# A change to a kernel

A Trainium2 kernel in raw Bass. Each change is traced through the code before it is run; then its result is given, and at the end why.

## The inputs

From the reference program:

~~~python
kernel_name = 'mk_macaron_d2_jaxref_r8_72b3ab'
~~~

The reference program's inputs, by name, type and shape:

~~~text
L0_attn_x: float32 [2, 1024, 256]
L0_attn_Wk: float32 [256, 256]
L0_attn_Wv: float32 [256, 256]
L0_attn_Wo: float32 [256, 256]
L0_attn_ln_gamma: float32 [256]
L0_attn_ln_beta: float32 [256]
L0_ffn_w_gate_router: float32 [8, 256]
L0_ffn_w_gate_proj: float32 [8, 96, 256]
L0_ffn_w_up_proj: float32 [8, 96, 256]
L0_ffn_w_down_proj: float32 [8, 256, 96]
L1_attn_wq_a: float32 [256, 64]
L1_attn_q_a_norm_w: float32 [64]
L1_attn_wq_b: float32 [64, 2048]
L1_attn_wkv_a: float32 [256, 128]
L1_attn_kv_a_norm_w: float32 [64]
L1_attn_wkv_b: float32 [64, 2048]
L1_attn_wo: float32 [1024, 256]
L1_ffn_gate_w: float32 [64, 256]
L1_ffn_w_gate: float32 [64, 176, 256]
L1_ffn_w_up: float32 [64, 176, 256]
L1_ffn_w_down: float32 [64, 256, 176]
L1_ffn_sh_gate: float32 [352, 256]
L1_ffn_sh_up: float32 [352, 256]
L1_ffn_sh_down: float32 [256, 352]
~~~

## The kernel

This version passes the check below. Parts that the changes do not touch are left out, as marked.

~~~python
from contextlib import ExitStack
import concourse.bass as bass
import numpy as np
# ... lines 4 to 9 stand in the diff
ACT = mybir.ActivationFunctionType
AX = mybir.AxisListType.X
P = 128
BATCH, SEQ, D = 2, 1024, 256
TOKENS = BATCH * SEQ
TILES = TOKENS // P
DK = D // P
GT = 4
GROUPS = TILES // GT
GW = GT * P
# ... lines 20 to 24 left out
HG = 8
# ... lines 26 to 34 left out
SHARED = [(0, 128), (128, 128), (256, 96)]
NH, NOPE, ROPE, RANK, VD = 16, 64, 64, 64, 64
SM_SCALE = (NOPE + ROPE) ** -0.5
KT_TILES = SEQ // P
class Steps:
    def __init__(self, eng, sem, base=0):
        self.eng, self.sem, self.base, self.n = eng, sem, base, 0
    def then(self, ins, apart=None):
        ins.then_inc(self.sem, 1)
        self.n += 1
        if apart is None:
            self.eng.wait_ge(self.sem, self.base + self.n)
        else:
            wait_apart(self.eng, self.sem, self.base + self.n, apart)
def wait_apart(eng, sem, value, core):
    eng.wait_ge(sem, value)
# ... lines 51 to 61 left out
class Core:
    def __init__(self, nc, ctx, io):
        self.nc, self.ctx, self.io = nc, ctx, io
        sb = lambda name, shape, dt=F32: ctx.enter_context(nc.sbuf_tensor(name, shape, dt))
        self.X = sb("X", [P, TILES, D])
        self.ident = sb("ident", [P, P])
        self.eps = sb("eps", [P, 2])
        self.unused = sb("unused", [1, 1])
        self.zero = sb("zero", [P, CT * D])
        self.slots_x = nc.dram_tensor("slots_x", [SLOTS, D], F32).ap()
        self.slots_y = nc.dram_tensor("slots_y", [SLOTS, D], F32).ap()
        self.cleared = ctx.enter_context(nc.semaphore("cleared"))
# ... lines 74 to 81 left out
        def sem(name):
            own.append(self.nc.alloc_semaphore(f"{prefix}_{name}"))
            return own[-1]
        ctx.callback(over)
        return sem
class Norm:
    BANKS = (6, 7)
    def __init__(self, core, ctx, name, sem, src, scale=None, shift=None, keep_xt=True):
        nc = core.nc
        self.core, self.src, self.scale, self.shift, self.keep_xt = core, src, scale, shift, keep_xt
        sb = lambda n, shape, dt=F32: ctx.enter_context(nc.sbuf_tensor(f"{name}_{n}", shape, dt))
# ... lines 93 to 104 left out
        self.turned = sem("xn_turned")
# ... lines 106 to 135 left out
    def scalar_copies(self, act, g, xg_free=None):
# ... lines 137 to 139 left out
        def copy(dst, k):
            if self.scale is None:
                return act.copy(dst, self.core.bank[self.BANKS[k]][:, :])
            return act.activation(dst, self.core.bank[self.BANKS[k]][:, :], ACT.Identity,
                                  bias=self.shift[:, k:k + 1], scale=self.scale[:, k:k + 1])
# ... lines 145 to 153 left out
def load_stage(core):
    nc, io = core.nc, core.io
    with ExitStack() as ctx:
        loaded = core.semaphores(ctx, "load")("loaded")
        block = ctx.enter_context(nc.Block())
        @block.sync
        def _(sp):
            x = io["x"].rearrange("(t p) d -> p t d", p=P)
            for q in range(4):
                sp.dma_start(core.X[:, 4 * q:4 * q + 4, :], x[:, 4 * q:4 * q + 4, :]).then_inc(loaded, 16)
            sp.dma_start(core.ident[:, :], io["ident"]).then_inc(loaded, 16)
            sp.wait_ge(loaded, 80)
        @block.vector
        def _(dve):
            dve.memset(core.zero[:, :], 0.0)
            dve.memset(core.eps[:, 0:1], LN_EPS)
            dve.memset(core.eps[:, 1:2], RMS_EPS)
# ... lines 171 to 178 left out
        block = ctx.enter_context(nc.Block())
        @block.sync
        def _(sp):
            out = core.io["out"].rearrange("(t p) d -> p t d", p=P)
            for q in range(4):
                sp.dma_start(out[:, 4 * q:4 * q + 4, :], core.X[:, 4 * q:4 * q + 4, :]).then_inc(stored, 16)
            sp.wait_ge(stored, 64)
def small_moe_stage(core, name, clear=False):
    nc, io, X, B = core.nc, core.io, core.X, core.bank
    ROUTE = 10
    with ExitStack() as ctx:
        sb = lambda n, shape, dt=F32: ctx.enter_context(nc.sbuf_tensor(f"{name}_{n}", shape, dt))
        sem = core.semaphores(ctx, f"{name}")
# ... lines 192 to 203 left out
        total = sb("total", [P, GT, 1])
        prob = sb("prob", [P, GT, 2])
        hot = sb("hot", [P, 2, GT, E0])
        weight = sb("weight", [P, GT, E0])
# ... lines 208 to 213 left out
        exp_done = sem("exp_done")
# ... lines 215 to 219 left out
        block = ctx.enter_context(nc.Block())
        @block.sync
        def _(sp):
            for dst, src in ((w_router, "l0_router"), (w_gate, "l0_gate"), (w_up, "l0_up"),
                             (w_down, "l0_down"), (iota, "iota8")):
                sp.dma_start(dst[:], io[src]).then_inc(weights_in, 16)
            if clear:
                clear_slots(core, sp)
# ... lines 228 to 336 left out
        keys = ctx.enter_context(core.nc.sbuf_tensor("keys", [P, H0 // HG, TOKENS], F32))
# ... lines 338 to 344 left out
    nc, io, B = core.nc, core.io, core.bank
    with ExitStack() as ctx:
        sb = lambda n, shape, dt=F32: ctx.enter_context(nc.sbuf_tensor(f"ttt_{n}", shape, dt))
        sem = core.semaphores(ctx, "ttt")
        norm = Norm(core, ctx, "ttt", sem, core.X)
        w_k = sb("w_k", [P, DK, D])
        w_k_rot = sb("w_k_rot", [P, DK, D])
        w_v = sb("w_v", [P, DK, D])
        cos = sb("cos", [P, TOKENS])
        sin = sb("sin", [P, TOKENS])
        turned_part = sb("turned_part", [P, 2, GW])
        values = sb("values", [P, GT, D])
# ... lines 357 to 363 left out
        block = ctx.enter_context(nc.Block())
        @block.sync
        def _(sp):
            for dst, src in ((w_k, "ttt_k"), (w_k_rot, "ttt_k_rot"), (w_v, "ttt_v"), (cos, "cos_a"), (sin, "sin_a")):
                sp.dma_start(dst[:], io[src]).then_inc(weights_in, 16)
            sp.sem_inc(values_out, 16)
            out = v_dram.rearrange("(t p) d -> p t d", p=P)
            with sp.Fori(0, GROUPS) as g:
                sp.wait_ge(values_read, g + 2)
                sp.dma_start(out[:, bass.ds(GT * g, GT), :], values[:, :, :]).then_inc(values_out, 16)
            sp.wait_ge(values_out, 16 * GROUPS + 16)
# ... lines 375 to 435 left out
    nc, io, B = core.nc, core.io, core.bank
    with ExitStack() as ctx:
        sb = lambda n, shape, dt=F32: ctx.enter_context(nc.sbuf_tensor(f"scan_{n}", shape, dt))
        sem = core.semaphores(ctx, "scan")
# ... lines 440 to 444 left out
        loaded = sem("loaded")
        spread = sem("spread")
        turned = sem("turned")
# ... lines 448 to 453 left out
        block = ctx.enter_context(nc.Block())
# ... lines 455 to 521 left out
        def _(act):
            def step(t, par, final):
                act.wait_ge(turned, t + 1)
                act.activation(k_tm[:, par, :, :], B[2 + par][:, :].rearrange("p (b k) -> p b k", k=P),
                               ACT.Copy, scale=-STEP_SCALE).then_inc(k_tm_done, 1)
            over_pairs(act, STEPS0, step)
def ttt_output(core, z_dram):
    nc, io, X, B = core.nc, core.io, core.X, core.bank
    with ExitStack() as ctx:
        sb = lambda n, shape, dt=F32: ctx.enter_context(nc.sbuf_tensor(f"tout_{n}", shape, dt))
        sem = core.semaphores(ctx, "tout")
# ... lines 533 to 537 left out
        loaded = sem("loaded")
        out_mm = sem("out_mm")
        added = sem("added")
        block = ctx.enter_context(nc.Block())
        @block.sync
        def _(sp):
            sp.dma_start(z[:, :, :], z_dram.rearrange("(t p) d -> p t d", p=P)).then_inc(loaded, 16)
            for dst, src in ((w_o, "ttt_o"), (gamma, "ttt_gamma"), (beta, "ttt_beta")):
                sp.dma_start(dst[:], io[src]).then_inc(loaded, 16)
# ... lines 547 to 563 left out
        def _(act):
            def group(g, last_group):
                if not last_group:
                    norm.scalar_std(act, g + 1)
                    norm.scalar_copies(act, g + 1, [(out_mm, g + 1)])
            norm.scalar_std(act, 0)
            act.wait_ge(loaded, 64)
            norm.scalar_copies(act, 0)
            over_groups(act, group)
# ... lines 573 to 589 left out
        weight = ctx.enter_context(nc.sbuf_tensor(f"{name}_weight", [P, TILES, K1], F32))
# ... lines 591 to 595 left out
    nc, io, X, B = core.nc, core.io, core.X, core.bank
# ... lines 597 to 601 left out
        sb = lambda n, shape, dt=F32: ctx.enter_context(nc.sbuf_tensor(f"{name}_r_{n}", shape, dt))
        sem = core.semaphores(ctx, f"{name}_r")
# ... lines 604 to 610 left out
        earlier = sb("earlier", [P, P], BF16)
        ones = sb("ones", [P, P], BF16)
        score = sb("score", [P, GT, E1])
        top = sb("top", [P, GT, 1])
        total = sb("total", [P, GT, 1])
        inverse = sb("inverse", [P, GT, 1])
# ... lines 617 to 622 left out
        before = sb("before", [P, E1])
# ... lines 624 to 635 left out
        exp_done = sem("exp_done")
        place_mm = sem("place_mm")
        slots_done = sem("slots_done")
        begun = sem("begun")
# ... lines 640 to 646 left out
        block = ctx.enter_context(nc.Block())
        @block.sync
        def _(sp):
            for dst, src in ((w_router, "l1_router"), (w_gate, "sh_gate"), (w_up, "sh_up"), (iota, "iota64"),
                             (earlier_f, "earlier")):
                sp.dma_start(dst[:], io[src]).then_inc(weights_in, 16)
            for c, (at, n) in enumerate(SHARED):
                sp.dma_start(w_down[0:n, c, :], io["sh_down"][at:at + n, :]).then_inc(weights_in, 16)
# ... lines 655 to 814 left out
def big_moe_experts(core, name):
    nc, io, B = core.nc, core.io, core.bank
    with ExitStack() as ctx:
        sb = lambda n, shape, dt=F32: ctx.enter_context(nc.sbuf_tensor(f"{name}_e_{n}", shape, dt))
        sem = core.semaphores(ctx, f"{name}_e")
# ... lines 820 to 829 left out
        loaded = [sem(f"loaded{i}") for i in range(2)]
        turned = sem("turned")
# ... lines 832 to 841 left out
        block = ctx.enter_context(nc.Block())
# ... lines 843 to 845 left out
        def _(sp):
            def load(e, par, again):
# ... lines 848 to 853 left out
                rows = io["l1_down"].rearrange("e f d -> f e d")
# ... lines 855 to 927 left out
        def _(dve):
# ... lines 929 to 942 left out
            dve.sem_inc(y_dve, 1)
            dve.sem_inc(hidden_done, 1)
# ... lines 945 to 950 left out
def big_moe_combine(core, name, weight, slot):
    nc, X = core.nc, core.X
    with ExitStack() as ctx:
        sb = lambda n, shape, dt=F32: ctx.enter_context(nc.sbuf_tensor(f"{name}_c_{n}", shape, dt))
        sem = core.semaphores(ctx, f"{name}_c")
        at = [sb(f"at{i}", [P, K1], U32) for i in range(2)]
        rows = [sb(f"rows{i}", [P, K1, D]) for i in range(2)]
        begun = sem("begun")
        picked = sem("picked")
        gathered = [sem(f"gathered{i}") for i in range(2)]
        summed = sem("summed")
        block = ctx.enter_context(nc.Block())
        @block.gpsimd
        def _(pool):
            def tile(t, par, left, nth):
                pool.wait_ge(picked, t + 1)
                pool.sem_inc(begun, 1)
                for k in range(K1):
                    pool.indirect_dma_start(out=rows[par][:, k, :], out_offset=None, in_=core.slots_y,
                                            in_offset=bass.IndirectOffsetOnAxis(ap=at[par][:, k:k + 1], axis=0),
                                            bounds_check=SLOTS - 1, oob_is_err=False).then_inc(gathered[par], 16)
            with pool.Fori(0, TILES // 2) as i:
                tile(2 * i, 0, 0, i + 1)
                tile(2 * i + 1, 1, 0, i + 1)
        @block.vector
        def _(dve):
            def pick(t, par):
                dve.tensor_copy(at[par][:, :], slot[:, t, :]).then_inc(picked, 1)
            def tile(t, par, left, nth):
                dve.wait_ge(gathered[par], 16 * K1 * nth)
                for k in range(K1):
                    dve.wait_ge(summed, K1 * t + k + 1)
                    dve.scalar_tensor_tensor(X[:, t, :], rows[par][:, k, :], weight[:, t, k:k + 1], X[:, t, :],
                                             ALU.mult, ALU.add).then_inc(summed, 1)
                if not left:
                    dve.wait_ge(summed, K1 * t + K1 + 1)
                    pick(t + 2, par)
            dve.memset(rows[0][:, :, :], 0.0)
            dve.memset(rows[1][:, :, :], 0.0).then_inc(summed, 1)
            dve.wait_ge(summed, 1)
# ... lines 991 to 994 left out
                tile(2 * i + 1, 1, 0, i + 1)
            tile(TILES - 2, 0, 2, TILES // 2)
# ... lines 997 to 1016 stand in the diff
        norm = Norm(core, ctx, "mlap", sem, X, keep_xt=False)
        w_a = sb("w_a", [P, DK, W])
        norm_w = sb("norm_w", [P, 2 * RANK])
        cos = sb("cos", [P, TILES, ROPE])
        sin = sb("sin", [P, TILES, ROPE])
        proj = sb("proj", [P, GT, W])
        square = sb("square", [P, GT, 2 * RANK])
        mean_sq = sb("mean_sq", [P, GT, 2])
# ... lines 1025 to 1031 stand in the diff
        proj_mm = sem("proj_mm")
# ... lines 1033 to 1039 stand in the diff
        def _(sp):
            for dst, src in ((w_a, "mla_a"), (norm_w, "mla_norms"), (cos, "cos_k"), (sin, "sin_k")):
                sp.dma_start(dst[:], io[src]).then_inc(weights_in, 16)
        @block.tensor
        def _(pe):
            def group(g, last_group):
                pe.wait_ge(norm.xg_done, g + 1)
                pe.wait_ge(chain, CHAIN * g + 1)
# ... lines 1048 to 1055 left out
                pe.wait_ge(chain, CHAIN * g + CHAIN + 1)
                pe.wait_ge(copied, g + 1)
# ... lines 1058 to 1061 left out
                last.then_inc(turned, 1)
            pe.sem_inc(turned, 1)
# ... lines 1064 to 1067 left out
        def _(act):
            def group(g, last_group):
# ... lines 1070 to 1072 left out
                act.wait_ge(chain, CHAIN * g + 4)
                act.activation(rms[:, :, :], mean_sq[:, :, :], ACT.Sqrt, bias=core.eps[:, 1:2],
# ... lines 1075 to 1092 stand in the diff
            def group(g, last_group):
                if not last_group:
                    norm.vector(dve, g + 1, [(norm.turned, g + 1)])
                s = Steps(dve, chain, CHAIN * g + 1)
                rows = bass.ds(GT * g, GT)
# ... lines 1098 to 1105 left out
                dve.wait_ge(turned, g + 1)
                dve.wait_ge(kept, g + 1)
                half = ROPE // 2
# ... lines 1109 to 1116 left out
                s.then(dve.reciprocal(inverse[:, :, :], rms[:, :, :]))
                s.then(dve.tensor_tensor(scaled[:, :, :].rearrange("p j (n r) -> p j n r", r=RANK),
# ... lines 1119 to 1128 stand in the diff
def mla_absorb(core, q_weight, q_swapped, o_weight):
    nc, io, B = core.nc, core.io, core.bank
# ... lines 1131 to 1155 stand in the diff
                rows = slice(0, RANK) if h % 2 == 0 else slice(RANK, 2 * RANK)
                last = pe.matmul(B[2 + h // 4][rows, (h // 2 % 2) * D:(h // 2 % 2 + 1) * D], w_v[:, h, :], w_o[:, h, :],
                                 start=True, stop=True)
# ... lines 1159 to 1209 stand in the diff
        out_act = sem("out_act")
        out_dve = sem("out_dve")
        out_mm = sem("out_mm")
        added = sem("added")
        block = ctx.enter_context(nc.Block())
        def over_blocks(eng, body):
            with eng.Fori(0, BATCH) as b:
# ... lines 1217 to 1301 stand in the diff
                    for c in range(NKT):
                        last = pe.transpose(B[4 + c // 4][:, (c % 4) * P:(c % 4 + 1) * P],
                                            heads[:, j, c * P:(c + 1) * P], core.ident[:, :])
                    last.then_inc(out_turned, 1)
# ... lines 1306 to 1359 stand in the diff
                dve.tensor_reduce(top[:, j % 2:j % 2 + 1], core.scores[j % 2][:, :], AX, ALU.max).then_inc(top_done, 1)
# ... lines 1361 to 1403 stand in the diff
def macaron(nc, io):
    with ExitStack() as ctx:
        core = Core(nc, ctx, io)
        load_stage(core)
        for stage in STAGES:
            stage(core)
        store_stage(core)
def rope_tables():
# ... lines 1412 to 1415 left out
    two = lambda a, b: np.concatenate([a, b], axis=1)
# ... lines 1417 to 1426 left out
    msc = (0.1 * 0.707 * np.log(factor) + 1.0) / 1.0
    cos1, sin1 = (np.cos(fr) * msc).astype(np.float32), (np.sin(fr) * msc).astype(np.float32)
# ... lines 1429 to 1435 stand in the diff
    rows = lambda w: w.reshape(DK, P, *w.shape[1:]).swapaxes(0, 1)
    half = DH0 // 2
# ... lines 1438 to 1459 left out
    swapped = np.roll(apart, ROPE // 2)
    wkv = i["L1_attn_wkv_a"]
    a["mla_a"] = rows(np.concatenate([i["L1_attn_wq_a"], wkv[:, :RANK], wkv[:, RANK:][:, apart]], axis=1))
# ... lines 1463 to 1469 stand in the diff
    a["mla_v"] = kv[:, :, NOPE:].transpose(2, 1, 0)
    a["mla_o"] = i["L1_attn_wo"].reshape(NH, VD, D).transpose(1, 0, 2)
# ... lines 1472 to 1479 left out
def kernel(**inputs):
# ... lines 1481 to 1484 left out
    io = {n.removeprefix("in_"): nc.dram_tensor(n, a.shape, mybir.dt.from_np(a.dtype), kind="ExternalInput").ap()
          for n, a in arrays.items()}
    io["out"] = nc.dram_tensor("out", (TOKENS, D), F32, kind="ExternalOutput").ap()
# ... lines 1488 to 1490 left out
~~~

## The check

Each version is built for the chip and then run in the instruction-level simulator with its race detector on. The run must end, and the outputs must be finite and agree with the reference within bounds. A version can fail by a data race, a semaphore race, a deadlock, NaN or inf, wrong values, a read of memory that it has not written, or a refusal by the build. The simulator fills memory that was never written with NaN and refuses most reads of bytes that still belong to an earlier tile.

## Change 1, to the kernel above

~~~diff
--- before.py
+++ after.py
@@ -4,6 +4,7 @@
 from concourse import mybir
 from concourse.alu_op_type import AluOpType as ALU
 F32 = mybir.dt.float32
+F32R = mybir.dt.float32r
 BF16 = mybir.dt.bfloat16
 U32 = mybir.dt.uint32
 I32 = mybir.dt.int32
@@ -997,20 +998,21 @@
             tile(TILES - 1, 1, 1, TILES // 2)
 def mla_stage(core):
     with ExitStack() as ctx:
-        sb = lambda n, shape: ctx.enter_context(core.nc.sbuf_tensor(f"mla_{n}", shape, F32))
-        latent = sb("latent", [P, TILES, RANK])
-        keys = sb("keys", [P, TOKENS])
+        sb = lambda n, shape, dt=F32R: ctx.enter_context(core.nc.sbuf_tensor(f"mla_{n}", shape, dt))
+        latent = sb("latent", [P, TILES, 2 * RANK])
+        keys_hi = sb("keys_hi", [P, TOKENS])
+        keys_lo = sb("keys_lo", [P, TOKENS])
         q_latent = sb("q_latent", [P, TOKENS])
-        q_weight = sb("q_weight", [RANK, NH, RANK + ROPE])
-        q_swapped = sb("q_swapped", [RANK, NH, ROPE])
-        o_weight = sb("o_weight", [P, NH // 2, D])
-        mla_project(core, latent, keys, q_latent)
+        q_weight = [sb(f"q_weight{i}", [P, NH, RANK + ROPE]) for i in range(2)]
+        q_swapped = [sb(f"q_swapped{i}", [P, NH, ROPE]) for i in range(2)]
+        o_weight = sb("o_weight", [P, NH // 2, D], F32)
+        mla_project(core, latent, keys_hi, keys_lo, q_latent)
         mla_absorb(core, q_weight, q_swapped, o_weight)
-        mla_attend(core, latent, keys, q_latent, q_weight, q_swapped, o_weight)
-def mla_project(core, latent, keys, q_latent):
+        mla_attend(core, latent, keys_hi, keys_lo, q_latent, q_weight, q_swapped, o_weight)
+def mla_project(core, latent, keys_hi, keys_lo, q_latent):
     nc, io, X, B = core.nc, core.io, core.X, core.bank
     W = 2 * RANK + ROPE
-    CHAIN = 7
+    CHAIN = 9
     with ExitStack() as ctx:
         sb = lambda n, shape, dt=F32: ctx.enter_context(nc.sbuf_tensor(f"mlap_{n}", shape, dt))
         sem = core.semaphores(ctx, "mlap")
@@ -1025,7 +1027,8 @@
         rms = sb("rms", [P, GT, 2])
         inverse = sb("inverse", [P, GT, 2])
         scaled = sb("scaled", [P, GT, 2 * RANK])
-        q_n = sb("q_n", [P, GT, P])
+        q_f = sb("q_f", [P, GT, RANK])
+        q_n = sb("q_n", [P, GT, 2 * RANK])
         k_n = sb("k_n", [P, GT, RANK + ROPE])
         crossed = sb("crossed", [P, GT, ROPE])
         weights_in = sem("weights_in")
@@ -1033,7 +1036,10 @@
         chain = sem("chain")
         rms_done = sem("rms_done")
         turned = sem("turned")
+        keys_copied = sem("keys_copied")
         copied = sem("copied")
+        begun = sem("begun")
+        kept_hi = sem("kept_hi")
         kept = sem("kept")
         block = ctx.enter_context(nc.Block())
         @block.sync
@@ -1075,18 +1081,22 @@
                                scale=1.0 / RANK).then_inc(rms_done, 1)
                 act.wait_ge(turned, g + 2)
                 act.copy(q_latent[:, bass.ds(GW * g, GW)], B[2][:, :])
-                act.copy(keys[:, bass.ds(GW * g, GW)], B[3][:, :]).then_inc(copied, 1)
-            act.sem_inc(copied, 1)
+                act.copy(keys_hi[:, bass.ds(GW * g, GW)], B[3][:, :]).then_inc(keys_copied, 1)
             norm.scalar_std(act, 0)
             norm.scalar_copies(act, 0)
             over_groups(act, group)
-            act.wait_ge(copied, GROUPS + 1)
         @block.gpsimd
         def _(pool):
             pool.sem_inc(kept, 1)
             with pool.Fori(0, GROUPS) as g:
                 pool.wait_ge(chain, CHAIN * g + CHAIN + 1)
-                pool.tensor_copy(latent[:, bass.ds(GT * g, GT), :], k_n[:, :, 0:RANK]).then_inc(kept, 1)
+                pool.sem_inc(begun, 1)
+                rows = bass.ds(GT * g, GT)
+                pool.tensor_copy(latent[:, rows, 0:RANK], k_n[:, :, 0:RANK]).then_inc(kept_hi, 1)
+                pool.wait_ge(kept_hi, g + 1)
+                pool.sem_inc(begun, 1)
+                pool.tensor_tensor(latent[:, rows, RANK:], k_n[:, :, 0:RANK], latent[:, rows, 0:RANK].bitcast(F32),
+                                   ALU.subtract).then_inc(kept, 1)
             pool.wait_ge(kept, GROUPS + 1)
         @block.vector
         def _(dve):
@@ -1119,10 +1129,17 @@
                                          proj[:, :, 0:2 * RANK].rearrange("p j (n r) -> p j n r", r=RANK),
                                          inverse[:, :, :].unsqueeze(3).to_broadcast([P, GT, 2, RANK]), ALU.mult))
                 wide = lambda w: w.unsqueeze(1).to_broadcast([P, GT, RANK])
-                dve.tensor_tensor(q_n[:, :, 0:RANK], scaled[:, :, 0:RANK], wide(norm_w[:, 0:RANK]), ALU.mult)
-                s.then(dve.tensor_tensor(k_n[:, :, 0:RANK], scaled[:, :, RANK:], wide(norm_w[:, RANK:]), ALU.mult))
+                dve.tensor_tensor(k_n[:, :, 0:RANK], scaled[:, :, RANK:], wide(norm_w[:, RANK:]), ALU.mult)
+                s.then(dve.tensor_tensor(q_f[:, :, :], scaled[:, :, 0:RANK], wide(norm_w[:, 0:RANK]), ALU.mult))
+                s.then(dve.tensor_copy(q_n[:, :, 0:RANK].bitcast(F32R), q_f[:, :, :]))
+                s.then(dve.tensor_tensor(q_n[:, :, RANK:].bitcast(F32R), q_f[:, :, :], q_n[:, :, 0:RANK], ALU.subtract))
                 assert s.n == CHAIN
-            dve.memset(q_n[:, :, :], 0.0).then_inc(chain, 1)
+                dve.wait_ge(keys_copied, g + 1)
+                at = bass.ds(GW * g, GW)
+                dve.tensor_tensor(keys_lo[:, at], B[3][:, :], keys_hi[:, at].bitcast(F32), ALU.subtract
+                                  ).then_inc(copied, 1)
+            dve.sem_inc(chain, 1)
+            dve.sem_inc(copied, 1)
             norm.vector(dve, 0)
             dve.wait_ge(weights_in, 64)
             over_groups(dve, group)
@@ -1131,25 +1148,29 @@
     with ExitStack() as ctx:
         sb = lambda n, shape, dt=F32: ctx.enter_context(nc.sbuf_tensor(f"mlab_{n}", shape, dt))
         sem = core.semaphores(ctx, "mlab")
-        w_q = sb("w_q", [NOPE, NH, RANK])
+        w_q = sb("w_q", [NOPE, NH, 2 * RANK])
         w_k = sb("w_k", [NOPE, NH, RANK])
         w_v = sb("w_v", [VD, NH, RANK])
         w_o = sb("w_o", [VD, NH, D])
+        weight = sb("weight", [P, NH, RANK + ROPE])
+        swapped = sb("swapped", [P, NH, ROPE])
         loaded = sem("loaded")
         q_mm = sem("q_mm")
         o_mm = sem("o_mm")
+        whole = sem("whole")
+        hi_done = sem("hi_done")
         block = ctx.enter_context(nc.Block())
         @block.sync
         def _(sp):
             for dst, src in ((w_q[:], "mla_q_nope"), (w_k[:], "mla_k"), (w_v[:], "mla_v"), (w_o[:], "mla_o"),
-                             (q_weight[:, :, RANK:], "mla_q_pe"), (q_swapped[:], "mla_q_pe_swapped")):
+                             (weight[0:RANK, :, RANK:], "mla_q_pe"), (weight[RANK:, :, RANK:], "mla_q_pe"),
+                             (swapped[0:RANK], "mla_q_pe_swapped"), (swapped[RANK:], "mla_q_pe_swapped")):
                 sp.dma_start(dst, io[src]).then_inc(loaded, 16)
-            sp.wait_ge(loaded, 96)
         @block.tensor
         def _(pe):
-            pe.wait_ge(loaded, 96)
+            pe.wait_ge(loaded, 128)
             for h in range(NH):
-                last = pe.matmul(B[h // 8][0:RANK, (h % 8) * RANK:(h % 8 + 1) * RANK], w_q[:, h, :], w_k[:, h, :],
+                last = pe.matmul(B[h // 8][:, (h % 8) * RANK:(h % 8 + 1) * RANK], w_q[:, h, :], w_k[:, h, :],
                                  start=True, stop=True)
             last.then_inc(q_mm, 1)
             for h in range(NH):
@@ -1159,51 +1180,74 @@
             last.then_inc(o_mm, 1)
         @block.vector
         def _(dve):
+            dve.wait_ge(loaded, 128)
             dve.wait_ge(q_mm, 1)
             for q in range(2):
-                dve.tensor_copy(q_weight[:, 8 * q:8 * q + 8, 0:RANK],
-                                B[q][0:RANK, :].rearrange("r (h c) -> r h c", c=RANK))
+                last = dve.tensor_copy(weight[:, 8 * q:8 * q + 8, 0:RANK],
+                                       B[q][:, :].rearrange("r (h c) -> r h c", c=RANK))
+            last.then_inc(whole, 1)
+            dve.wait_ge(whole, 1)
+            dve.tensor_copy(q_weight[0][:], weight[:])
+            dve.tensor_copy(q_swapped[0][:], swapped[:]).then_inc(hi_done, 1)
+            dve.wait_ge(hi_done, 1)
+            dve.tensor_tensor(q_weight[1][:], weight[:], q_weight[0][:].bitcast(F32), ALU.subtract)
+            dve.tensor_tensor(q_swapped[1][:], swapped[:], q_swapped[0][:].bitcast(F32), ALU.subtract)
         @block.scalar
         def _(act):
             act.wait_ge(o_mm, 1)
             for q in range(4):
                 act.copy(o_weight[:, 2 * q:2 * q + 2, :], B[2 + q][:, :].rearrange("p (h d) -> p h d", d=D))
-def mla_attend(core, latent, keys, q_latent, q_weight, q_swapped, o_weight):
+def mla_attend(core, latent, keys_hi, keys_lo, q_latent, q_weight, q_swapped, o_weight):
     nc, io, X, B = core.nc, core.io, core.X, core.bank
-    UB_ = GT * NH
     NKT = SEQ // P
+    LAST = NH - 1
+    SHARES = [(0, 3), (3, 6), (6, 8)]
+    ROTATE = 3
     with ExitStack() as ctx:
         sb = lambda n, shape, dt=F32: ctx.enter_context(nc.sbuf_tensor(f"att_{n}", shape, dt))
         sem = core.semaphores(ctx, "att")
         cos = sb("cos", [P, SEQ])
         sin = sb("sin", [P, SEQ])
-        q_w = [sb(f"q_w{i}", [P, RANK + ROPE]) for i in range(2)]
-        q_s = [sb(f"q_s{i}", [P, RANK + ROPE]) for i in range(2)]
+        q_w = [[sb(f"q_w{i}{k}", [P, RANK + ROPE], F32R) for k in range(2)] for i in range(2)]
+        q_s = [[sb(f"q_s{i}{k}", [P, RANK + ROPE], F32R) for k in range(2)] for i in range(2)]
+        values = sb("values", [P, NKT, 2 * RANK], F32R)
         crossed = sb("crossed", [P, GW])
-        query = [sb(f"query{i}", [P, GW]) for i in range(2)]
+        raw = sb("raw", [P, GW])
+        query_hi = [sb(f"query_hi{i}", [P, GW], F32R) for i in range(2)]
+        query_lo = [sb(f"query_lo{i}", [P, GW], F32R) for i in range(2)]
         top = sb("top", [P, 2])
         bias = sb("bias", [P, 2])
-        total = sb("total", [P, 2])
-        inverse = sb("inverse", [P, 2])
+        total = sb("total", [P, NH, GT])
+        inverse = sb("inverse", [P, GT])
         probs = [sb(f"probs{i}", [P, SEQ]) for i in range(2)]
-        turned_probs = sb("turned_probs", [P, NKT, P])
+        turned_hi = [sb(f"turned_hi{i}", [P, NKT, GW], F32R) for i in range(2)]
+        turned_lo = [sb(f"turned_lo{i}", [P, NKT, GW], F32R) for i in range(2)]
+        average = sb("average", [P, GW])
+        summed = sb("summed", [P, GT, RANK])
         heads = sb("heads", [P, GT, NH * RANK])
+        turned_heads = sb("turned_heads", [P, NKT, P])
         loaded = sem("loaded")
         zeroed = sem("zeroed")
+        begun = sem("begun")
+        values_done = sem("values_done")
         q_w_done = sem("q_w_done")
         cross_mm = sem("cross_mm")
-        cross_done = sem("cross_done")
+        cross_read = sem("cross_read")
         query_mm = sem("query_mm")
-        query_part = sem("query_part")
+        query_read = sem("query_read")
+        rotating = sem("rotating")
         query_done = sem("query_done")
         score_mm = sem("score_mm")
         top_done = sem("top_done")
         bias_done = sem("bias_done")
         exp_done = sem("exp_done")
-        turned = sem("turned")
-        turn_act = sem("turn_act")
-        turn_dve = sem("turn_dve")
+        turned = [sem(f"turned{q}") for q in range(2)]
+        hi_done = [sem(f"hi_done{q}") for q in range(2)]
+        lo_done = [sem(f"lo_done{q}") for q in range(2)]
         average_mm = sem("average_mm")
+        average_read = sem("average_read")
+        back_mm = sem("back_mm")
+        sum_done = sem("sum_done")
         inverse_done = sem("inverse_done")
         heads_done = sem("heads_done")
         out_turned = sem("out_turned")
@@ -1217,85 +1261,100 @@
                 with eng.Fori(0, 2) as half:
                     body(2 * b + half, b, half)
         def over_heads(eng, n, body):
-            with eng.Fori(0, NH // 2 - 1) as i:
-                body(2 * i, NH * n + 2 * i, 0, False)
-                body(2 * i + 1, NH * n + 2 * i + 1, 1, False)
-            body(NH - 2, NH * n + NH - 2, 0, False)
-            body(NH - 1, NH * n + NH - 1, 1, True)
+            for h in (0, 1):
+                body(h, NH * n + h, h, h)
+            with eng.Fori(0, NH // 2 - 2) as i:
+                body(2 * i + 2, NH * n + 2 * i + 2, 0, None)
+                body(2 * i + 3, NH * n + 2 * i + 3, 1, None)
+            for h in (LAST - 1, LAST):
+                body(h, NH * n + h, h % 2, h)
         @block.sync
         def _(sp):
             sp.dma_start(cos[:, :], io["cos_q"]).then_inc(loaded, 16)
             sp.dma_start(sin[:, :], io["sin_q"]).then_inc(loaded, 16)
-        @block.gpsimd
-        def _(pool):
-            for buffer in (*q_w, *q_s):
-                last = pool.memset(buffer[:, :], 0.0)
-            last.then_inc(zeroed, 1)
-            pool.wait_ge(zeroed, 1)
-            with pool.Fori(0, BATCH * 2) as n:
-                def head(h, hh, par):
-                    pool.wait_ge(query_mm, hh + 1)
-                    pool.tensor_copy(q_w[par][0:RANK, :], q_weight[:, h, :])
-                    pool.tensor_copy(q_s[par][0:RANK, RANK:], q_swapped[:, h, :]).then_inc(q_w_done, 1)
-                with pool.Fori(0, NH // 2) as i:
-                    head(2 * i, NH * n + 2 * i, 0)
-                    head(2 * i + 1, NH * n + 2 * i + 1, 1)
         @block.tensor
         def _(pe):
             def cross(n, hh, par):
                 pe.wait_ge(q_w_done, hh + 1)
-                pe.wait_ge(query_done, hh + 1)
-                pe.matmul(B[7][:, :], q_s[par][:, :], q_latent[:, bass.ds(GW * n, GW)],
-                          start=True, stop=True).then_inc(cross_mm, 1)
+                for k in range(2):
+                    last = pe.matmul(B[7][:, :], q_s[par][k][:, :], q_latent[:, bass.ds(GW * n, GW)],
+                                     start=(k == 0), stop=(k == 1))
+                last.then_inc(cross_mm, 1)
             def project(n, hh, par):
-                pe.wait_ge(cross_done, hh + 1)
-                pe.matmul(B[7][:, :], q_w[par][:, :], q_latent[:, bass.ds(GW * n, GW)],
-                          start=True, stop=True).then_inc(query_mm, 1)
+                pe.wait_ge(cross_read, hh + 1)
+                for k in range(2):
+                    last = pe.matmul(B[7][:, :], q_w[par][k][:, :], q_latent[:, bass.ds(GW * n, GW)],
+                                     start=(k == 0), stop=(k == 1))
+                last.then_inc(query_mm, 1)
             def scores(b, hh, par, j):
                 u = GT * hh + j
                 pe.wait_ge(query_done, hh + 2)
                 pe.wait_ge(exp_done, u + 1)
+                at = slice(j * P, (j + 1) * P)
+                passes = ((query_hi[par], keys_hi), (query_hi[par], keys_lo), (query_lo[par], keys_hi))
                 for c in range(2):
-                    last = pe.matmul(B[2 * (j % 2) + c][:, :], query[par][:, j * P:(j + 1) * P],
-                                     keys[:, bass.ds(SEQ * b + 512 * c, 512)], start=True, stop=True)
+                    for k, (q, key) in enumerate(passes):
+                        last = pe.matmul(B[2 * (j % 2) + c][:, :], q[:, at], key[:, bass.ds(SEQ * b + 512 * c, 512)],
+                                         start=(k == 0), stop=(k == 2))
                 last.then_inc(score_mm, 1)
             def turn(hh, j):
                 u = GT * hh + j
                 pe.wait_ge(exp_done, u + 3)
-                pe.wait_ge(turn_act, u + 1)
-                pe.wait_ge(turn_dve, u + 1)
-                for c in range(NKT):
-                    last = pe.transpose(B[4 + c // 4][:, (c % 4) * P:(c % 4 + 1) * P],
-                                        probs[j % 2][:, c * P:(c + 1) * P], core.ident[:, :])
-                last.then_inc(turned, 1)
-            def average(b, hh, j):
-                u = GT * hh + j
-                pe.wait_ge(turn_act, u + 2)
-                pe.wait_ge(turn_dve, u + 2)
-                pe.wait_ge(heads_done, u + 1)
-                for c in range(NKT):
-                    last = pe.matmul(B[6][:, 0:RANK], turned_probs[:, c, :], latent[:, NKT * b + c, :],
-                                     start=(c == 0), stop=(c == NKT - 1))
-                last.then_inc(average_mm, 1)
+                for q in range(2):
+                    pe.wait_ge(lo_done[q], u + 1)
+                    for c in range(4):
+                        last = pe.transpose(B[4 + q][:, c * P:(c + 1) * P],
+                                            probs[j % 2][:, (4 * q + c) * P:(4 * q + c + 1) * P], core.ident[:, :])
+                    last.then_inc(turned[q], 1)
+            def averages(hh, par, first, end):
+                if first == 0:
+                    pe.wait_ge(lo_done[0], GT * hh + GT + 1)
+                    pe.wait_ge(lo_done[1], GT * hh + GT + 1)
+                    pe.wait_ge(average_read, hh + 1)
+                for c in range(first, end):
+                    for part in (turned_hi, turned_lo):
+                        last = pe.matmul(B[6][:, :], values[:, c, :], part[par][:, c, :],
+                                         start=(c == 0 and part is turned_hi), stop=(c == NKT - 1 and part is turned_lo))
+                if end == NKT:
+                    last.then_inc(average_mm, 1)
+            def back(hh):
+                pe.wait_ge(average_read, hh + 2)
+                for j in range(GT):
+                    last = pe.transpose(B[7][:, j * P:(j + 1) * P], average[:, j * P:(j + 1) * P], core.ident[:, :])
+                last.then_inc(back_mm, 1)
             def block_of_queries(n, b, half):
+                pe.wait_ge(sum_done, NH * n + 1)
                 cross(n, NH * n, 0)
                 project(n, NH * n, 0)
+                pe.wait_ge(query_read, NH * n + 1)
+                cross(n, NH * n + 1, 1)
+                project(n, NH * n + 1, 1)
+                pe.wait_ge(values_done, n + 1)
                 scores(b, NH * n, 0, 0)
                 scores(b, NH * n, 0, 1)
-                def head(h, hh, par, last_head):
+                def head(h, hh, par, stage):
                     for j in range(GT):
                         turn(hh, j)
                         if j < 2:
                             scores(b, hh, par, j + 2)
-                        elif not last_head:
+                        elif stage != LAST:
                             scores(b, hh + 1, 1 - par, j - 2)
-                        average(b, hh, j)
-                        if j == 0 and not last_head:
-                            cross(n, hh + 1, 1 - par)
-                        if j == 1 and not last_head:
-                            project(n, hh + 1, 1 - par)
+                        if stage != 0 and j < 3:
+                            averages(hh - 1, 1 - par, *SHARES[j])
+                        if j == 0 and stage not in (0, 1):
+                            pe.wait_ge(query_read, hh + 1 if stage == LAST else hh + 2)
+                            back(hh - 2)
+                        if j == 2 and stage not in (LAST - 1, LAST):
+                            pe.wait_ge(sum_done, hh + 1 if stage == 0 else hh)
+                            cross(n, hh + 2, par)
+                        if j == 3 and stage not in (LAST - 1, LAST):
+                            project(n, hh + 2, par)
                 over_heads(pe, n, head)
-                pe.wait_ge(heads_done, UB_ * n + UB_ + 1)
+                back(NH * n + LAST - 1)
+                averages(NH * n + LAST, LAST % 2, 0, NKT)
+                pe.wait_ge(sum_done, NH * n + NH)
+                back(NH * n + LAST)
+                pe.wait_ge(heads_done, NH * n + NH + 1)
                 for j in range(GT):
                     t = GT * n + j
                     pe.wait_ge(added, t + 1)
@@ -1306,54 +1365,106 @@
                     pe.wait_ge(out_act, t + 1)
                     pe.wait_ge(out_dve, t + 1)
                     for c in range(NH // 2):
-                        last = pe.matmul(B[6][:, 0:D], turned_probs[:, c, :], o_weight[:, c, :],
+                        last = pe.matmul(B[6][:, 0:D], turned_heads[:, c, :], o_weight[:, c, :],
                                          start=(c == 0), stop=(c == NH // 2 - 1))
                     last.then_inc(out_mm, 1)
                 pe.wait_ge(added, GT * n + GT + 1)
             pe.sem_inc(query_mm, 2)
+            pe.sem_inc(average_mm, 2)
+            pe.sem_inc(back_mm, 1)
             over_blocks(pe, block_of_queries)
         @block.scalar
         def _(act):
-            def exps(hh, j):
-                u = GT * hh + j
-                act.wait_ge(bias_done, u + 1)
+            def read_cross(hh):
+                act.wait_ge(cross_mm, hh + 1)
+                act.wait_ge(query_done, hh + 1)
+                act.copy(crossed[:, :], B[7][:, :]).then_inc(cross_read, 1)
+            def read_query(hh):
+                act.wait_ge(query_mm, hh + 3)
+                act.copy(raw[:, :], B[7][:, :]).then_inc(query_read, 1)
+            def exps(h, hh, j):
+                act.wait_ge(bias_done, GT * hh + j + 1)
                 act.activation(probs[j % 2][:, :], core.scores[j % 2][:, :], ACT.Exp, bias=bias[:, j % 2:j % 2 + 1],
-                               scale=SM_SCALE, accum_out=total[:, j % 2:j % 2 + 1]).then_inc(exp_done, 1)
-            def copy_turned(hh, j):
-                u = GT * hh + j
-                act.wait_ge(turned, u + 1)
-                act.copy(turned_probs[:, 0:4, :], B[4][:, :].rearrange("p (c k) -> p c k", k=P)).then_inc(turn_act, 1)
+                               scale=SM_SCALE, accum_out=total[:, h, j:j + 1]).then_inc(exp_done, 1)
+            def read_average(hh):
+                act.wait_ge(average_mm, hh + 3)
+                act.wait_ge(back_mm, hh + 1)
+                act.copy(average[:, :], B[6][:, :]).then_inc(average_read, 1)
             def block_of_queries(n, b, half):
-                exps(NH * n, 0)
-                exps(NH * n, 1)
-                def head(h, hh, par, last_head):
+                for h in (0, 1):
+                    read_cross(NH * n + h)
+                    read_query(NH * n + h)
+                exps(0, NH * n, 0)
+                exps(0, NH * n, 1)
+                def head(h, hh, par, stage):
+                    act.wait_ge(average_mm, hh + 1)
                     for j in range(GT):
-                        copy_turned(hh, j)
+                        for q in range(2):
+                            act.wait_ge(turned[q], GT * hh + j + 1)
+                            act.copy(turned_hi[par][:, 4 * q:4 * q + 4, j * P:(j + 1) * P],
+                                     B[4 + q][:, :].rearrange("p (c k) -> p c k", k=P)).then_inc(hi_done[q], 1)
                         if j < 2:
-                            exps(hh, j + 2)
-                        elif not last_head:
-                            exps(hh + 1, j - 2)
+                            exps(h, hh, j + 2)
+                        elif stage != LAST:
+                            exps(h + 1, hh + 1, j - 2)
+                        if j == 2 and stage != 0:
+                            read_average(hh - 1)
+                        if j == 2 and stage not in (LAST - 1, LAST):
+                            read_cross(hh + 2)
+                        if j == 3 and stage not in (LAST - 1, LAST):
+                            read_query(hh + 2)
                 over_heads(act, n, head)
+                read_average(NH * n + LAST)
                 for j in range(GT):
                     act.wait_ge(out_turned, GT * n + j + 1)
-                    act.copy(turned_probs[:, 0:4, :], B[4][:, :].rearrange("p (c k) -> p c k", k=P)).then_inc(out_act, 1)
+                    act.copy(turned_heads[:, 0:4, :], B[4][:, :].rearrange("p (c k) -> p c k", k=P)).then_inc(out_act, 1)
             act.sem_inc(exp_done, 2)
-            act.sem_inc(turn_act, 1)
+            act.sem_inc(average_read, 1)
             over_blocks(act, block_of_queries)
+        @block.gpsimd
+        def _(pool):
+            def after(sem, value):
+                pool.wait_ge(sem, value)
+                pool.sem_inc(begun, 1)
+            def weights(h, hh, par):
+                after(query_mm, hh + 1)
+                for k in range(2):
+                    pool.tensor_copy(q_w[par][k][:, :], q_weight[k][:, h, :])
+                    last = pool.tensor_copy(q_s[par][k][:, RANK:], q_swapped[k][:, h, :])
+                last.then_inc(q_w_done, 1)
+            def rotate(hh, par, half):
+                at = bass.ds(GW * half, GW)
+                s = Steps(pool, rotating, ROTATE * hh)
+                after(query_read, hh + 1)
+                pool.tensor_tensor(raw[:, :], raw[:, :], cos[:, at], ALU.mult)
+                s.then(pool.tensor_tensor(crossed[:, :], crossed[:, :], sin[:, at], ALU.mult))
+                s.then(pool.tensor_tensor(raw[:, :], raw[:, :], crossed[:, :], ALU.add))
+                pool.sem_inc(begun, 1)
+                s.then(pool.tensor_copy(query_hi[par][:, :], raw[:, :]))
+                pool.tensor_tensor(query_lo[par][:, :], raw[:, :], query_hi[par][:, :].bitcast(F32), ALU.subtract
+                                   ).then_inc(query_done, 1)
+                assert s.n == ROTATE
+            def block_of_queries(n, b, half):
+                weights(0, NH * n, 0)
+                weights(1, NH * n + 1, 1)
+                after(average_mm, NH * n + 2)
+                pool.tensor_copy(values[:, :, :], latent[:, bass.ds(NKT * b, NKT), :]).then_inc(values_done, 1)
+                with pool.Fori(0, NH // 2 - 1) as i:
+                    for k in range(2):
+                        rotate(NH * n + 2 * i + k, k, half)
+                        weights(2 * i + k + 2, NH * n + 2 * i + k + 2, k)
+                for k in range(2):
+                    rotate(NH * n + NH - 2 + k, k, half)
+            for i in range(2):
+                for k in range(2):
+                    last = pool.tensor_copy(q_s[i][k][:, :], core.zero[:, 0:P])
+            last.then_inc(zeroed, 1)
+            pool.wait_ge(zeroed, 1)
+            pool.wait_ge(loaded, 32)
+            pool.sem_inc(query_done, 1)
+            over_blocks(pool, block_of_queries)
         @block.vector
         def _(dve):
-            def cross(half, hh):
-                dve.wait_ge(cross_mm, hh + 1)
-                dve.tensor_tensor(crossed[RANK:P, :], B[7][RANK:P, :], sin[RANK:P, bass.ds(GW * half, GW)],
-                                  ALU.mult).then_inc(cross_done, 1)
-            def rotate(half, hh, par):
-                dve.wait_ge(query_mm, hh + 3)
-                dve.tensor_copy(query[par][0:RANK, :], B[7][0:RANK, :])
-                dve.tensor_tensor(query[par][RANK:P, :], B[7][RANK:P, :], cos[RANK:P, bass.ds(GW * half, GW)],
-                                  ALU.mult).then_inc(query_part, 1)
-                dve.wait_ge(query_part, hh + 1)
-                dve.tensor_tensor(query[par][RANK:P, :], query[par][RANK:P, :], crossed[RANK:P, :],
-                                  ALU.add).then_inc(query_done, 1)
             def maxima(hh, j):
                 u = GT * hh + j
                 dve.wait_ge(score_mm, u + 1)
@@ -1361,43 +1472,48 @@
                 dve.wait_ge(top_done, u + 1)
                 dve.tensor_scalar(bias[:, j % 2:j % 2 + 1], top[:, j % 2:j % 2 + 1], -SM_SCALE, None,
                                   ALU.mult).then_inc(bias_done, 1)
+            def normalise(h, hh):
+                dve.wait_ge(back_mm, hh + 2)
+                dve.wait_ge(heads_done, hh + 1)
+                dve.reciprocal(inverse[:, :], total[:, h, :]).then_inc(inverse_done, 1)
+                dve.tensor_reduce(summed[:, :, :], B[7][:, :].rearrange("p (j k r) -> p j r k", k=2, r=RANK),
+                                  AX, ALU.add).then_inc(sum_done, 1)
+                dve.wait_ge(inverse_done, hh + 1)
+                dve.wait_ge(sum_done, hh + 2)
+                dve.tensor_tensor(heads[:, :, bass.ds(RANK * h, RANK)], summed[:, :, :],
+                                  inverse[:, :].unsqueeze(2).to_broadcast([P, GT, RANK]), ALU.mult
+                                  ).then_inc(heads_done, 1)
             def block_of_queries(n, b, half):
-                cross(half, NH * n)
-                rotate(half, NH * n, 0)
                 maxima(NH * n, 0)
                 maxima(NH * n, 1)
-                def head(h, hh, par, last_head):
+                def head(h, hh, par, stage):
                     for j in range(GT):
-                        u = GT * hh + j
-                        dve.wait_ge(turned, u + 1)
-                        dve.tensor_copy(turned_probs[:, 4:8, :], B[5][:, :].rearrange("p (c k) -> p c k", k=P)
-                                        ).then_inc(turn_dve, 1)
-                        dve.reciprocal(inverse[:, j % 2:j % 2 + 1], total[:, j % 2:j % 2 + 1]).then_inc(inverse_done, 1)
+                        for q in range(2):
+                            rows = (slice(None), slice(4 * q, 4 * q + 4), slice(j * P, (j + 1) * P))
+                            dve.wait_ge(hi_done[q], GT * hh + j + 1)
+                            dve.tensor_tensor(turned_lo[par][rows], B[4 + q][:, :].rearrange("p (c k) -> p c k", k=P),
+                                              turned_hi[par][rows].bitcast(F32), ALU.subtract).then_inc(lo_done[q], 1)
                         if j < 2:
                             maxima(hh, j + 2)
-                        elif not last_head:
+                        elif stage != LAST:
                             maxima(hh + 1, j - 2)
-                        dve.wait_ge(average_mm, u + 1)
-                        dve.wait_ge(inverse_done, u + 1)
-                        dve.tensor_scalar(heads[:, j, bass.ds(RANK * h, RANK)], B[6][:, 0:RANK],
-                                          inverse[:, j % 2:j % 2 + 1], None, ALU.mult).then_inc(heads_done, 1)
-                        if j == 0 and not last_head:
-                            cross(half, hh + 1)
-                        if j == 1 and not last_head:
-                            rotate(half, hh + 1, 1 - par)
+                        if j == 1 and stage not in (0, 1):
+                            normalise(h - 2, hh - 2)
                 over_heads(dve, n, head)
+                normalise(LAST - 1, NH * n + LAST - 1)
+                normalise(LAST, NH * n + LAST)
                 for j in range(GT):
                     t = GT * n + j
                     dve.wait_ge(out_turned, t + 1)
-                    dve.tensor_copy(turned_probs[:, 4:8, :], B[5][:, :].rearrange("p (c k) -> p c k", k=P)
+                    dve.tensor_copy(turned_heads[:, 4:8, :], B[5][:, :].rearrange("p (c k) -> p c k", k=P)
                                     ).then_inc(out_dve, 1)
                     dve.wait_ge(out_mm, t + 1)
                     dve.tensor_tensor(X[:, t, :], X[:, t, :], B[6][:, 0:D], ALU.add).then_inc(added, 1)
-            dve.sem_inc(query_done, 1)
-            dve.sem_inc(turn_dve, 1)
+            dve.sem_inc(lo_done[0], 1)
+            dve.sem_inc(lo_done[1], 1)
             dve.sem_inc(heads_done, 1)
+            dve.sem_inc(sum_done, 1)
             dve.sem_inc(added, 1)
-            dve.wait_ge(loaded, 32)
             over_blocks(dve, block_of_queries)
 STAGES = [lambda c: small_moe_stage(c, "ffn_a", clear=True), ttt_stage, lambda c: small_moe_stage(c, "ffn_b"),
           lambda c: big_moe_stage(c, "moe_a"), mla_stage, lambda c: big_moe_stage(c, "moe_b")]
@@ -1429,7 +1545,8 @@
     tok = lambda a: a.reshape(KT_TILES, P, -1).transpose(1, 0, 2)
     return {
         "cos_a": cos_a, "sin_a": sin_a,
-        "cos_q": np.tile(two(cos1, cos1).T, (2, 1)), "sin_q": np.tile(two(-sin1, sin1).T, (2, 1)),
+        "cos_q": np.concatenate([np.ones((RANK, SEQ), np.float32), two(cos1, cos1).T]),
+        "sin_q": np.concatenate([np.zeros((RANK, SEQ), np.float32), two(-sin1, sin1).T]),
         "cos_k": np.tile(tok(two(cos1, cos1)), (1, BATCH, 1)), "sin_k": np.tile(tok(two(-sin1, sin1)), (1, BATCH, 1)),
     }
 def laid_out(i):
@@ -1463,7 +1580,7 @@
     a["mla_norms"] = np.tile(np.concatenate([i["L1_attn_q_a_norm_w"], i["L1_attn_kv_a_norm_w"]])[None], (P, 1))
     wq = i["L1_attn_wq_b"].reshape(RANK, NH, NOPE + ROPE)
     kv = i["L1_attn_wkv_b"].reshape(RANK, NH, NOPE + VD)
-    a["mla_q_nope"] = wq[:, :, :NOPE].transpose(2, 1, 0)
+    a["mla_q_nope"] = np.tile(wq[:, :, :NOPE].transpose(2, 1, 0), (1, 1, 2))
     a["mla_q_pe"] = wq[:, :, NOPE:][:, :, apart]
     a["mla_q_pe_swapped"] = wq[:, :, NOPE:][:, :, swapped]
     a["mla_k"] = kv[:, :, :NOPE].transpose(2, 1, 0)
~~~

### Trace

1. The diff, in order.
 - `F32R` is added.
 - `mla_stage`: `latent` widens to `2 * RANK`, `keys` splits into `keys_hi` and `keys_lo`, and the weights double.
 - `mla_project`: `CHAIN` 7→9, with `q_f`, `keys_copied`, `kept_hi`, `begun`. DVE now writes `keys_lo` from B[3] and signals `copied`. The seeding memset of `q_n` becomes `dve.sem_inc(chain, 1)`.
 - `mla_absorb`: 128-row output in B[0..1], `weight` and `swapped`, eight DMAs, a hi/lo split.
 - `mla_attend`: two-head lookahead. B[0..3] hold scores, B[4..5] transposes, B[6] averages, B[7] cross, project and back. The rotation moves to Pool.
 - Tables: `cos_q`, `sin_q` and `mla_q_nope` change shape or content.

2. Project chain count. The old tail made one `s.then` of `q_n` and `k_n`. The new tail makes three: `q_f`, the hi copy and the lo subtraction. 7+2=9 matches `CHAIN`. The additions are at the end, so `CHAIN * g + 4` keeps its meaning. The lost memset leaves no unwritten `q_n` column: 0:64 and 64:128 are both written before the transpose, which waits `CHAIN * g + CHAIN + 1`.

3. Can B[3] be overwritten while DVE subtracts? `copied` starts at 1, and DVE increments it after `keys_copied`. PE at group 1 waits `copied` 2, so group 0's ACT copies and DVE read are over. At g=0 DVE waits `keys_copied` 1. ACT needs `turned` 2, and PE gives it after the chain that DVE has already finished. No cycle, since the norm for g+1 is issued by DVE earlier in its group. The last `copied` increment has no waiter, but `summed` in `big_moe_combine` also ends unawaited, and `o_weight` relies on the block's end for completion.

4. Pool's `latent`. The hi half is written with `kept_hi`, and `kept_hi >= g + 1` precedes the subtraction. DVE rewrites `k_n` only after `kept >= g + 1`, one increment per group plus the seed. Closed.

5. Absorb. Eight loads give 128, waited by PE and DVE. `w_q[:, h, :]` is 64×128 and `w_k[:, h, :]` 64×64, giving 128×64; eight heads fill 512 columns, one bank. Tiling `mla_q_nope` supplies both row halves. DVE waits `whole` before reading `weight`, and `hi_done` before subtracting. `q_latent` stacks hi over lo, so the doubled weight rows sum to the full product.

6. First block of `mla_attend`, n=0. Pool zeros `q_s` from `core.zero` (filled in the load stage), waits `zeroed` and `loaded` 32, then seeds `query_done` 1. `weights(0)` and `weights(1)` need `query_mm` 1 and 2 against a seed of 2. PE: `sum_done` 1 is the seed; `cross(0)` signals `cross_mm` 1; ACT needs `query_done` 1; `cross_read` 1 releases `project(0)`, making `query_mm` 3. `read_query(0)` gives `query_read` 1, which releases `cross(1)` and Pool's `rotate(0)`, so `query_done` is 2 and `read_cross(1)` goes on. Pool's values copy waits `average_mm` 2, the seed. No cycle.

7. Pool rotation. Crossed product, sum and hi copy make `s.n` 3 = `ROTATE`, from a base of 0 at hh=0. The first `raw` product has no increment, but the next operation's wait follows it elementwise on the same partitions. `raw` is rewritten only after `read_cross(hh)` saw `query_done >= hh + 1`. `query_hi[par]` is rewritten after `query_read hh + 1`, behind `project(hh)`, which for h >= 2 PE issues at j==3 of head hh-2, after its last scores at j==1. The Trainium skill's PSUM page says matmuls start and complete in program order, so these reads are over.

8. Middle head, hh=5. ACT waits `average_mm` 6: seed 2 plus heads 0..3, so `turned_hi[1]`, last used by head 3, is free; DVE's `turned_lo` inherits this through `hi_done`. PE at j=0: `turn(5,0)` waits `exp_done` 23 and `lo_done` 21, counts of 20 completed units plus one. `averages(4)` needs `lo_done` 21 and `average_read` 5 (seed plus heads 0..3). `back(3)` needs `query_read` 7 (queries 0..6, read at head 4) and `average_read` 5. DVE at j=1 needs `back_mm` 5, available. At j=2 `cross(7)` needs `sum_done` 5, which is seed plus 0..3. ACT then reads average 4 at `average_mm` 7 and `back_mm` 5. Everything awaited is issued earlier in the streams. `scores(6,0)` needs `query_done` 8, from rotations 0..6, and `rotate(6)` follows `query_read` 7. Closed.

9. Last head and drain. At h=15, `back(13)` waits `query_read` 16, the last query. After the loop `back(14)` writes B[7] with no explicit `sum_done` wait: can `normalise(13)` still be reading it? DVE runs that at j==1, before `lo_done` for j==2; PE's `turn(15,3)` waits for that j==2 increment and precedes `back(14)`. DVE is strict FIFO by the TensorE page, so the read is finished. Likewise `back(13)` against `normalise(12)`, through `turn(14,3)`. `averages(15)` needs `average_read` 16, and then `sum_done` 16 guards `back(15)`, whose `average_read` 17 comes from ACT's final `read_average`, with `back_mm` 16. `heads_done` 17 ends the block's heads.

10. Block change. n=1: `sum_done` 17 and `average_mm` 18 demand all sixteen heads, so B[7] and `values` are free. B[6] is free after `added`. B[4] and B[5] follow `out_act` and `out_dve`. For h=0, `cross(2)` asks `sum_done` hh+1=17 and for h=1 hh=17, consistent.

11. Arithmetic and operands. `values` rows give hi over lo in B[6]; `back` plus the reduction over k joins them. Ones and zeros in the tables pass the absorbed rows unchanged. Scores drop only lo·lo. DVE uses one PSUM input at a time; Pool touches SBUF only. Both matmul operands are float32r in the changed products, outputs at most 512 columns. `start` appears once per bank group.

12. Space. Attend buffers: 8192+2048+2048+4096+4096+8192+288+8192+65536+2048+1024+16384+4096=126240. MLA buffers: 32768+16384+8192+8192=65536. X, ident, eps and unused: 16384+512+8+4=16908. Sum 208684 against about 212,800, leaving about 4,100 for `zero`, 1024·CT. CT is in a left-out line; up to 4 it fits before padding. That remains open and does not support a refusal.

13. Weighing. No printed order failed. The riskiest access is `back(14)` over B[7], closed by `lo_done` in `turn(15,3)`. The residual risk is the narrow SBUF margin. The forecast is a pass.

Verdict before the run: it passes the check (chance of passing: 75 in 100).

### Result

The version passed the check.

## Why change 1 passed

A near version failed with a data race:

~~~text
RaceCondition: Serialization hazard (Pool instruction with Q7 core 4 reading SBUF partitions 64-79 then Pool instruction with Q7 core 0 reading SBUF partitions 64-79): the earlier instruction is Pool instruction #221 and engine Pool is only synchronized with Pool instructions through #216 when the current instruction issues; two Q7 cores both reading, or both writing, the same 16 SBUF partitions at the same time can corrupt data and hang the Pool engine (seen on trn2 hardware). Make the Pool engine wait for the earlier instruction's completion before it issues the current one.
Earlier instruction:
[cut]
~~~

From that version to this one:

~~~diff
--- before.py
+++ after.py
@@ -1379,5 +1379,5 @@
                 act.wait_ge(cross_mm, hh + 1)
                 act.wait_ge(query_done, hh + 1)
-                act.copy(crossed[RANK:P, :], B[7][RANK:P, :]).then_inc(cross_read, 1)
+                act.copy(crossed[:, :], B[7][:, :]).then_inc(cross_read, 1)
             def read_query(hh):
                 act.wait_ge(query_mm, hh + 3)
@@ -1437,7 +1437,7 @@
                 s = Steps(pool, rotating, ROTATE * hh)
                 after(query_read, hh + 1)
-                pool.tensor_tensor(raw[RANK:P, :], raw[RANK:P, :], cos[RANK:P, at], ALU.mult)
-                s.then(pool.tensor_tensor(crossed[RANK:P, :], crossed[RANK:P, :], sin[RANK:P, at], ALU.mult))
-                s.then(pool.tensor_tensor(raw[RANK:P, :], raw[RANK:P, :], crossed[RANK:P, :], ALU.add))
+                pool.tensor_tensor(raw[:, :], raw[:, :], cos[:, at], ALU.mult)
+                s.then(pool.tensor_tensor(crossed[:, :], crossed[:, :], sin[:, at], ALU.mult))
+                s.then(pool.tensor_tensor(raw[:, :], raw[:, :], crossed[:, :], ALU.add))
                 pool.sem_inc(begun, 1)
                 s.then(pool.tensor_copy(query_hi[par][:, :], raw[:, :]))
@@ -1546,5 +1546,6 @@
     return {
         "cos_a": cos_a, "sin_a": sin_a,
-        "cos_q": np.tile(two(cos1, cos1).T, (2, 1)), "sin_q": np.tile(two(-sin1, sin1).T, (2, 1)),
+        "cos_q": np.concatenate([np.ones((RANK, SEQ), np.float32), two(cos1, cos1).T]),
+        "sin_q": np.concatenate([np.zeros((RANK, SEQ), np.float32), two(-sin1, sin1).T]),
         "cos_k": np.tile(tok(two(cos1, cos1)), (1, BATCH, 1)), "sin_k": np.tile(tok(two(-sin1, sin1)), (1, BATCH, 1)),
     }
~~~

The fragile place is `rotate`, which shares Pool with full-height copies. The near version ran its `raw` and `crossed` products on `RANK:P`, start partition 64, so Q7 core 0 handled partitions 64-79. The full-height copies start at 0, so core 4 handles 64-79 there. The message names that pair: core 4 reading 64-79, then core 0 reading them, with Pool synchronized only through #216 and the earlier instruction at #221.

Likely the pair is a full-height copy and the first product of `rotate`. In the first block, `after(query_read, hh + 1)` passes once `project(0)` has been read. That proves `weights(0)` done, since `cross(0)` waited for `q_w_done`, but not `weights(1)` or the `values` copy.

The same missing wait stands in the passing version. What protects it is `pool.tensor_tensor(raw[:, :], raw[:, :], cos[:, at], ALU.mult)` and its two companions: every operand now starts at partition 0, so each 16-partition group stays with one core. The full-height `act.copy(crossed[:, :], B[7][:, :])` fills the rows now read, and the ones and zeros in `cos_q` and `sin_q` leave rows 0-63 unchanged.

The deciding rule is the message's: two cores may not both read the same 16 partitions without a wait.

On a chip. No chip run of this version is shown, and a pass in the simulator leaves that open.

The trace in hindsight. Step 7 came closest, noting that the `raw` products work "elementwise on the same partitions", but among Pool instructions it compared only those inside `rotate`. No step compared their start partition with the `weights` and `values` copies queued before them, so the pass was reached without closing the main risk. Step 13 therefore misplaced the risk when it named `back(14)` over B[7] and the SBUF margin.

Step 8 is false in one count: "`exp_done` 23 and `lo_done` 21, counts of 20 completed units plus one". `exp_done` has a seed of 2, so 23 means 21 completed units; only `lo_done` 21 means 20 plus one.

Step 11 is too wide in "Both matmul operands are float32r in the changed products": that holds for `cross`, `project`, `scores` and `averages`, but the changed absorb product of `w_q` and `w_k` and the output product of `turned_heads` and `o_weight` have float32 operands on both sides.

Step 12 rested on the left-out `CT`; its recounted sum is 208684, leaving about 4,100, and the accepted build settles that doubt.

To carry over. When elementwise work moves onto Pool, compare the start partition of each Pool operand with those of earlier Pool instructions that no Pool wait or explicit drain covers: where two operands that are both read, or both written, cover the same 16 partitions, different starts put different Q7 cores on them.
